# A change to a kernel

A Trainium2 kernel in raw Bass. Each change is traced through the code before it is run; then its result is given, and at the end why.

## The inputs

From the reference program:

~~~python
kernel_name = 'mk_seq_postln_d1_jaxref_r8_1719be'
_drawn_inputs = setup_inputs
def setup_inputs(seed: int=0):
    np.random.seed(seed)
    _w = jnp.asarray
    def _L0_attn_setup():
        import jax, jax.numpy as jnp
        import numpy as np
        import math
        N_HEADS = 16
        WINDOW_SIZE = 128
        DILATION = 4
        def _sparse_mask(S, window, dilation):
            i = jnp.arange(S)[:, None]
            j = jnp.arange(S)[None, :]
            win = (j <= i) & (j >= i - window + 1)
            base = i - window - dilation
            dil = (j <= base) & (jnp.mod(base - j, dilation) == 0)
            return win | dil
        key = jax.random.key(seed)
        k1, k2, k3 = jax.random.split(key, 3)
        B, S, D = (2, 256, 128)
        x = jax.random.normal(k1, (B, S, D), dtype=jnp.float32)
        qkv = 0.01 * jax.random.normal(k2, (3 * D, D), dtype=jnp.float32)
        wo = 0.01 * jax.random.normal(k3, (D, D), dtype=jnp.float32)
        return {'x': x, 'qkv': qkv, 'wo': wo}
    _L0_attn_in = _L0_attn_setup()
    def _L0_ffn_setup():
        import jax, jax.numpy as jnp
        import numpy as np
        NUM_EXPERTS = 8
        TOP_K = 2
        D = 128
        H = 4 * D
        B, S = (4, 256)
        key = jax.random.key(seed)
        ks = jax.random.split(key, 8)
        s = 0.02
        return {'x': jax.random.normal(ks[0], (B, S, D), dtype=jnp.float32), 'gate_w': jax.random.normal(ks[1], (NUM_EXPERTS, D), dtype=jnp.float32) * s, 'gate_b': jnp.zeros((NUM_EXPERTS,), dtype=jnp.float32), 'w1': jax.random.normal(ks[2], (NUM_EXPERTS, D, H), dtype=jnp.float32) * s, 'b1': jnp.zeros((NUM_EXPERTS, H), dtype=jnp.float32), 'w2': jax.random.normal(ks[3], (NUM_EXPERTS, H, D), dtype=jnp.float32) * s, 'b2': jnp.zeros((NUM_EXPERTS, D), dtype=jnp.float32)}
    _L0_ffn_in = _L0_ffn_setup()
    _d = {'L0_attn_x': _L0_attn_in['x'], 'L0_attn_qkv': _L0_attn_in['qkv'], 'L0_attn_wo': _L0_attn_in['wo'], 'L0_ffn_gate_w': _L0_ffn_in['gate_w'], 'L0_ffn_gate_b': _L0_ffn_in['gate_b'], 'L0_ffn_w1': _L0_ffn_in['w1'], 'L0_ffn_b1': _L0_ffn_in['b1'], 'L0_ffn_w2': _L0_ffn_in['w2'], 'L0_ffn_b2': _L0_ffn_in['b2']}
    _x0 = _d['L0_attn_x']
    _d['L0_attn_x'] = jax.random.normal(jax.random.fold_in(jax.random.key(seed), 1), (8, 512, 128), dtype=_x0.dtype)
    del _x0
    return _d
def setup_inputs(seed=0):
    import zlib
    import numpy as np
    out = dict(_drawn_inputs(seed))
    spreads = {'L0_ffn_gate_b': (0.0, 0.1), 'L0_ffn_b1': (0.0, 0.485), 'L0_ffn_b2': (0.0, 0.1)}
    factors = {'L0_attn_qkv': 8.0, 'L0_attn_wo': 8.0}
    for name, (base, spread) in spreads.items():
        noise = np.random.default_rng([zlib.crc32(name.encode()), seed]).standard_normal(out[name].shape)
        drawn = base * np.exp(spread * noise) if base else spread * noise
        out[name] = jnp.asarray(drawn.astype(out[name].dtype))
    for name, factor in factors.items():
        out[name] = (out[name] * factor).astype(out[name].dtype)
    return out
~~~

## The kernel

This version passes the check below. Parts that the changes do not touch are left out, as marked.

~~~python
from contextlib import ExitStack
import concourse.bass as bass
from concourse import mybir
FP32 = mybir.dt.float32
FP32R = mybir.dt.float32r
BF16 = mybir.dt.bfloat16
ALU = mybir.AluOpType
ACT = mybir.ActivationFunctionType
AX = mybir.AxisListType
B, S, D = 8, 512, 128
H, DH = 16, 8
P = 128
NB = S // P
TB = B * NB
WINDOW, DILATION = 128, 4
E, FH = 8, 512
NCH = FH // P
CH = E * NCH
# ... lines 19 to 21 left out
BELOW = -3e38
G = 4
UNITS = 4
SLOTS = G * UNITS
# ... lines 26 to 28 left out
VW = DH + 1
# ... lines 30 to 34 left out
NC3 = 3
PREP = [(0, "xT"), (2, "q"), (3, "k"), (10, "V")]
POST = [(4, "OA"), (6, "OB"), (7, "AT"), (8, "proj"), (12, "yT"), (14, "gate")]
MAXES = [(1, "m1"), (5, "m2"), (9, "m3"), (13, "m0")]
# ... lines 39 to 45 stand in the diff
def is_at(b, n):
    return isinstance(b, int) and b == n
def body_steps(b):
    return BODY_FIRST if is_at(b, 0) else BODY_LAST if is_at(b, B - 1) else BODY_MID
def in_body(b, name):
    k = [n for _, n in body_steps(b)].index(name) + 1
    if is_at(b, 0):
        return len(START) + k
    if is_at(b, B - 1):
# ... lines 55 to 60 stand in the diff
        return in_body(b, name)
    if is_at(b, B - 1):
        return BASE_TAIL + [n for _, n in POST].index(name) + 1
    return in_body(b + 1, name)
# ... lines 65 to 70 stand in the diff
        return 3 * B if is_at(f, B - 1) else 2 + 2 + 3 * f + 1
    k = 1 if name == "wT" else 2
    if is_at(f, 0):
        return k
    if is_at(f, 1):
        return 2 + k
    return 2 + 2 + 3 * (f - 2) + 1 + k
def build(nc, x, qkv, wo, gate_w, gate_b, w1, b1, w2, b2, maskq, maskk, stack_rows, ident, select, out):
    ctx = ExitStack()
    with ctx:
        def sb(name, shape, dt=FP32):
            return ctx.enter_context(nc.sbuf_tensor(name, shape, dt))
        def pb(name):
            return ctx.enter_context(nc.psum_tensor(name, [P, S], FP32))
        def sem(name):
            return ctx.enter_context(nc.semaphore(name))
        QS = sb("QS", [P, 2, H, S], FP32R)
        KS = sb("KS", [P, 2, UNITS, S], FP32R)
        split = sb("split", [P, 4, S], FP32R)
        PR = sb("PR", [P, 2, G, PW])
        VA = sb("VA", [P, 2, NB, H, 2 * VW])
        yT_all = sb("yT_all", [P, B, S])
        logits = sb("logits", [P, TB, E])
        w_all = sb("w_all", [P, TB, 2, E], FP32R)
        W1 = sb("W1", [P, E, FH])
        x_in = sb("x_in", [P, NB, D])
        y = sb("y", [P, NB, D])
        xT = sb("xT", [P, S])
# ... lines 99 to 101 left out
        mask_q = sb("mask_q", [P, S], BF16)
        mask_k = sb("mask_k", [P, S], BF16)
        idf = sb("idf", [P, P])
        idb = sb("idb", [P, P], BF16)
        sel = sb("sel", [2 * E, E, P], FP32R)
        wrows = W1[:, 4, :].rearrange("p (i d) -> p i d", i=4)
        grows = W1[:, 6, 0:P]
        select_in = W1[0:2 * E, 0:2, :].rearrange("j a c -> j (a c)")
        WT = sb("WT", [P, 4, D])
        gwT = sb("gwT", [P, E])
        b1T = sb("b1T", [P, CH])
        b2s = sb("b2s", [2 * E, D])
        gbias = sb("gbias", [P, E])
        rank = sb("rank", [P, E])
        mx = sb("mx", [P, 2, NB, G])
        rec = sb("rec", [P, 2, NB, G, 2])
        stats = sb("stats", [P, NB, 6])
        mean_var = sb("mean_var", [P, NB, 2])
        var_eps = sb("var_eps", [P, NB])
# ... lines 121 to 126 stand in the diff
        ST = [pb(f"ST{i}") for i in range(3)]
        SM = [pb(f"SM{i}") for i in range(2)]
        OP = [pb(f"OP{i}") for i in range(2)]
        SIDE = pb("SIDE")
        HB = ST + [OP[1]]
        OE = SM
# ... lines 133 to 138 stand in the diff
        side_filled, side_drained = sem("side_filled"), sem("side_drained")
        hi_ready, scratch_in, stack_in, mrow_in = sem("hi_ready"), sem("scratch_in"), sem("stack_in"), sem("mrow_in")
        smax_filled, smax_read = sem("smax_filled"), sem("smax_read")
        st_filled, exp_done, masked, pv_done, o_copied = sem("st_filled"), sem("exp_done"), sem("masked"), sem("pv_done"), sem("o_copied")
        norm_step, ln_step, y_ready = sem("norm_step"), sem("ln_step"), sem("y_ready")
        gate_step, gexp_ready, gdiff_ready, kept = sem("gate_step"), sem("gexp_ready"), sem("gdiff_ready"), sem("kept")
        w1_split, w2_split, y_split = sem("w1_split"), sem("w2_split"), sem("y_split")
        h_filled, gelu_done, hhi_done, hlo_done = sem("h_filled"), sem("gelu_done"), sem("hhi_done"), sem("hlo_done")
        w2_done, wb_filled, wb_copied = sem("w2_done"), sem("wb_filled"), sem("wb_copied")
        scaled, added, ff_filled, ff_drained = sem("scaled"), sem("added"), sem("ff_filled"), sem("ff_drained")
        wtok_ready, ff_step, out_in = sem("wtok_ready"), sem("ff_step"), sem("out_in")
        sel_in, sel_ready = sem("sel_in"), sem("sel_ready")
        past_wait = sem("past_wait")
        var_ready, rstd_ready = sem("var_ready"), sem("rstd_ready")
        prf = PR[:, :, :, :].rearrange("p a g c -> p (a g c)")
        hf = [prf[:, S * i:S * (i + 1)] for i in range(4)]
        wb_sb = [prf[:, S * (4 + i):S * (5 + i)] for i in range(2)]
# ... lines 156 to 162 stand in the diff
        STACK_IN = 16 * 2 * G
        SCRATCH_IN = 16 * 6
# ... lines 165 to 174 left out
        def unit_of(b, p, s):
            return (b, p, s) if s < UNITS else (b + 1, 1 - p, s - UNITS)
# ... lines 177 to 188 stand in the diff
            sp.dma_start(b2s[E:2 * E, :], b2[:, :]).then_inc(mask_in, 16)
            sp.dma_start(gbias[:], gate_b.rearrange("(o e) -> o e", o=1).broadcast_to([P, E])).then_inc(mask_in, 16)
            sp.dma_start(select_in, select[:, :]).then_inc(sel_in, 16)
            sp.dma_start(y[:], x_v[0]).then_inc(xres_loaded, 16)
            def m_rows(b, p, s):
                sp.wait_ge(side_drained, side_of(f"m{s}", b))
                for g in range(G):
                    sp.dma_start(QS[32 * g + ROW_M:32 * g + ROW_M + 1, p, G * g + s, :].bitcast(FP32),
                                 m_row[g:g + 1, s % 2, :].bitcast(FP32)).then_inc(mrow_in, 16)
            def stacks(b, p):
                for j, name in enumerate("qk"):
                    sp.wait_ge(side_drained, side_of(name, b))
                    for t, lo in enumerate([(0, 0, 1), (0, 1, 0)][j]):
# ... lines 202 to 207 stand in the diff
                        dst = KS[rows, p, :, :] if j else QS[rows, p, 4 * g:4 * g + 4, :]
                        src = scratch[j].rearrange("(r h) c -> r h c", h=H)[:, 4 * g:4 * g + 4, :]
# ... lines 210 to 216 stand in the diff
            sp.dma_start(x_in[:], x_v[1]).then_inc(x_loaded, 16)
            m_rows(0, 0, 0)
            sp.wait_ge(sel_ready, 1)
            sp.dma_start(W1[:], w1.rearrange("e d f -> d e f")).then_inc(w1_in, 16)
            def body(b, p):
                m_rows(b, p, 1)
                if not is_at(b, B - 1):
                    if not is_at(b, 0):
                        sp.wait_ge(st_filled, b * (SLOTS * NC3))
# ... lines 226 to 228 left out
                    else:
                        sp.wait_ge(stack_in, STACK_IN)
# ... lines 231 to 236 stand in the diff
                if not is_at(b, B - 1):
                    sp.wait_ge(side_filled, side_of("xT", b + 1))
                    own_wait(nc.sync)
# ... lines 240 to 248 stand in the diff
            batches(sp, store)
            sp.wait_ge(out_in, 16 * (B + 1))
            sp.wait_ge(x_loaded, 16 * (B + 1))
            sp.wait_ge(scratch_in, B * SCRATCH_IN + 32)
        @block.gpsimd
        def _(pool):
# ... lines 255 to 261 stand in the diff
            nc.gpsimd.tensor_copy(sel[:].rearrange("j e p -> j (e p)"), select_in).then_inc(sel_ready, 1)
            def mask_own(b, s):
                pool.wait_ge(exp_done, (b * UNITS + s + 1) * (G * NC3))
# ... lines 265 to 272 left out
            def normalise(f):
                power(f)
                pool.wait_ge(rstd_ready, f + 1)
                own_wait(nc.gpsimd)
                for k in range(NB):
                    last = nc.gpsimd.tensor_scalar(y[:, k, :], y[:, k, :], mean_var[:, k, 0:1], rstd[:, k:k + 1],
                                                   ALU.subtract, ALU.mult)
                last.then_inc(y_ready, 1)
            def keep(f):
                pool.wait_ge(side_drained, side_of("yT", f))
                nc.gpsimd.tensor_copy(yT_all[:, bass.ds(f, 1), :].rearrange("p o c -> p (o c)"), T[:, :]).then_inc(kept, 1)
            def body(b, p):
# ... lines 285 to 288 left out
                mask_own(b, 2)
                if not is_at(b, 0):
# ... lines 291 to 298 stand in the diff
                    pool.wait_ge(ff_drained, ff_side_of("b2", f))
                else:
                    pool.wait_ge(added, f * E + e)
                nc.gpsimd.tensor_tensor(acc[p], acc[p], part[e % 2], ALU.add).then_inc(added, 1)
# ... lines 303 to 308 stand in the diff
            power(B - 1 + B)
        @block.scalar
        def _(act):
            def copy_side(dst, src, name, b, scale=None):
                act.wait_ge(side_filled, side_of(name, b))
                if scale is None:
                    return nc.scalar.copy(dst, src)
                return nc.scalar.mul(dst, src, scale)
            def evacuate(name, b, p):
                if name == "xT":
                    copy_side(xT[:], SIDE[:], name, b).then_inc(side_drained, 1)
                elif name in "qk":
                    if not is_at(b, 0):
                        act.wait_ge(scratch_in, b * SCRATCH_IN + 32)
                    copy_side(split[:, 2 * "qk".index(name), :], SIDE[:], name, b).then_inc(hi_ready, 1)
# ... lines 324 to 336 stand in the diff
                    if not (isinstance(u, int) and u < 2):
                        act.wait_ge(mrow_in, (u - 1) * (16 * G))
                    copy_side(m_row[:, s % 2, :], SIDE[0:G, :], name, b, -1.0).then_inc(side_drained, 1)
                elif name == "AT":
                    if not is_at(b, 0):
                        act.wait_ge(kept, b + 1)
# ... lines 343 to 369 stand in the diff
                    s, g = divmod(i, G)
                    u = b * UNITS + s
                    if g == 0 and not (isinstance(u, int) and u < 2):
                        act.wait_ge(pv_done, u - 1)
                    for c in range(NC3):
                        act.wait_ge(st_filled, b * (SLOTS * NC3) + i * NC3 + c + 1)
# ... lines 376 to 378 left out
                        if c == 1:
                            for name in [n for j, n in body_steps(b) if j == i]:
# ... lines 381 to 384 left out
                                else:
                                    evacuate(name, b - 1, 1 - p)
                    if i == 4 and not is_at(b, 0):
# ... lines 388 to 398 stand in the diff
            def hidden_hi(f, m):
                n = f * CH + m
# ... lines 401 to 403 left out
                nc.scalar.copy(KS[:, 0, m % 4, :], hf[m % 4]).then_inc(hhi_done, 1)
            def ff_body(f, p):
                for m in range(CH):
# ... lines 407 to 415 left out
                    if m % NCH == 1:
                        e = m // NCH
                        act.wait_ge(wb_filled, f * E + e + 1)
# ... lines 419 to 427 stand in the diff
        def _(dve):
            for e in range(E):
                nc.vector.memset(rank[:, e:e + 1], float(E - e))
# ... lines 431 to 443 stand in the diff
                def step(ins):
                    k[0] += 1
                    ins.then_inc(sem_, 1)
                    dve.wait_ge(sem_, before + k[0])
                    assert k[0] <= per
                return step
# ... lines 450 to 479 left out
            def post(name, b):
                dve.wait_ge(side_filled, side_of(name, b))
                if name in ("OA", "OB"):
                    half = "OA OB".split().index(name)
                    step = chain(norm_step, b * 2 + half, 1)
                    o = SIDE[:].rearrange("p (k g w) -> p k g w", k=NB, g=G)
                    step(nc.vector.reciprocal(rec[:, half], o[:, :, :, DH:2 * VW:VW]))
                    a = att[:].rearrange("p k (g s d) -> p k g s d", g=G, s=UNITS)
                    for t in range(2):
                        last = nc.vector.tensor_tensor(
                            a[:, :, :, 2 * half + t, :], o[:, :, :, VW * t:VW * t + DH],
                            rec[:, half, :, :, t].unsqueeze(3).broadcast_to([P, NB, G, DH]), ALU.mult)
                    last.then_inc(side_drained, 1)
                elif name == "proj":
                    step = chain(ln_step, b * 2, 2)
                    dve.wait_ge(xres_loaded, (b + 1) * 16)
                    last = nc.vector.tensor_tensor(y[:], SIDE[:].rearrange("p (k d) -> p k d", k=NB), y[:], ALU.add)
                    last.then_inc(side_drained, 1)
                    dve.wait_ge(side_drained, side_of(name, b))
                    bn_stats(y, step)
                    variance(step)
                elif name == "gate":
# ... lines 502 to 539 stand in the diff
                    for c in range(NC3):
                        maxima(0, 0, s, g, c)
            def body(b, p):
                for i in range(SLOTS):
                    s, g = divmod(i, G)
                    for c in range(NC3):
                        if not (is_at(b, B - 1) and s >= 2):
                            maxima(*unit_of(b, p, s + 2), g, c)
                        if c == 1:
                            for name in [n for j, n in body_steps(b) if j == i]:
                                if name in ("q", "k"):
# ... lines 551 to 582 stand in the diff
                if not (is_at(f, 0) and e < 2):
                    dve.wait_ge(added, f * E + e - 1)
                nc.vector.tensor_tensor(part[e % 2], OE[e % 2][:], wb_sb[e % 2], ALU.mult).then_inc(scaled, 1)
            def finish(f, p, steps):
                result = SIDE[:].rearrange("p (k d) -> p k d", k=NB)
                dst = out_sb[p].rearrange("p (k d) -> p k d", k=NB)
                step = chain(ff_step, f * 2 + min(steps), 2)
# ... lines 590 to 601 left out
                if 3 in steps:
                    last.then_inc(ff_drained, 1)
            def ff_body(f, p):
# ... lines 605 to 611 stand in the diff
                    if m % NCH == 3:
                        e = m // NCH - 1
                        if e >= 0:
# ... lines 615 to 620 stand in the diff
                        if m == 18:
                            dve.wait_ge(ff_filled, ff_side_of("wT", f))
                            take_w(f + 1)
                        if m == 26:
# ... lines 625 to 635 stand in the diff
        @block.tensor
        def _(pe):
            mm = nc.tensor.matmul
            def side(name, b):
                pe.wait_ge(side_drained, side_of(name, b) - 1)
            def blocks(k):
                return slice(k * P, (k + 1) * P)
            def side_step(name, b):
                side(name, b)
                if name == "xT":
                    pe.wait_ge(x_loaded, (b + 1) * 16)
                    for k in range(NB):
                        last = nc.tensor.transpose(SIDE[:, blocks(k)], x_in[:, k, :], idf[:])
                elif name in ("q", "k"):
                    last = mm(SIDE[:], WT[:, "qk".index(name), :], xT[:], start=True, stop=True)
# ... lines 651 to 656 stand in the diff
                    for k in range(NB):
                        last = nc.tensor.transpose(SIDE[0:G, blocks(k)], mx[:, s % 2, k, :], idf[:])
                elif name in ("OA", "OB"):
                    half = "OA OB".split().index(name)
                    pe.wait_ge(o_copied, b * 2 + half + 1)
# ... lines 662 to 699 left out
            def outputs(b, p, s, kb):
                pe.wait_ge(masked, (b * UNITS + s) * NB + kb + 1)
                if kb == 0:
                    if s == 0:
                        pe.wait_ge(side_drained, side_of("V", b))
                    if s % 2 == 0 and not is_at(b, 0):
                        pe.wait_ge(o_copied, b * 2 - 1 + s // 2)
                for g in range(G):
                    last = mm(OP[s // 2][32 * g:32 * g + 2 * VW, kb * P:S], VA[:, p, kb, G * g + s, :],
                              PR[:, s % 2, g, OFF[kb]:OFF[kb] + S - kb * P],
                              start=(s % 2 == 0 and kb == 0), stop=(s % 2 == 1 and kb == NB - 1), skip_group_check=True)
                if kb == NB - 1:
                    last.then_inc(pv_done, 1)
            def side_steps_of(b, i):
                for name in [n for j, n in body_steps(b) if j == i]:
                    if name in ("xT", "q", "k", "V", "m0"):
                        side_step(name, b + 1)
                    elif name[0] == "m":
# ... lines 718 to 740 stand in the diff
            def body(b, p):
                for i in range(SLOTS):
                    s, g = divmod(i, G)
                    if g == 0:
                        pe.wait_ge(mrow_in, (b * UNITS + s + 1) * (16 * G))
# ... lines 746 to 753 left out
                    if s:
                        outputs(b, p, s - 1, g)
# ... lines 756 to 767 stand in the diff
                last.then_inc(ff_filled, 1)
            def biases(f, p):
                pe.wait_ge(ff_drained, ff_side_of("b2", f) - 1)
                mm(SIDE[:], b2s[:], wT[:, p, :].bitcast(FP32), start=True, stop=True).then_inc(ff_filled, 1)
            def result(f, p):
                pe.wait_ge(ff_drained, ff_side_of("out", f) - 1)
# ... lines 774 to 777 left out
            def spread(f, p, e):
                if not (is_at(f, 0) and e == 0):
                    pe.wait_ge(wb_copied, f * E + e)
                mm(WB[:], sel[:, e, :], wT[:, p, :], start=True, stop=True).then_inc(wb_filled, 1)
            def first_product(f, p, m):
                e, c = divmod(m, NCH)
# ... lines 784 to 789 stand in the diff
                    pe.wait_ge(gelu_done, n - 3)
                for k, (a, b_) in enumerate(((0, 0), (0, 1), (1, 0))):
# ... lines 792 to 805 left out
            def ff_body(f, p):
                for m in range(CH):
                    if m % NCH == 0:
                        spread(f, p, m // NCH)
                    first_product(f, p, m)
                    if m >= LAG:
# ... lines 812 to 817 stand in the diff
                        if m == 20:
                            weights_T(f + 1, 1 - p)
                        if m == 24:
# ... lines 821 to 827 stand in the diff
            result(B - 1, 1)
def kernel(**inputs):
# ... lines 830 to 850 left out
    data.update(maskq=maskq, maskk=maskk, stack_rows=stack_rows, ident=ident, select=select)
# ... lines 852 to 859 left out
~~~

## The check

Each version is built for the chip and then run in the instruction-level simulator with its race detector on. The run must end, and the outputs must be finite and agree with the reference within bounds. A version can fail by a data race, a semaphore race, a deadlock, NaN or inf, wrong values, a read of memory that it has not written, or a refusal by the build. The simulator fills memory that was never written with NaN and refuses most reads of bytes that still belong to an earlier tile. The race detector takes semaphore waits and drains, with what follows from them, as order. Queue order serves between TensorE's matmuls and transposes, except in the row-tile case below; on another engine it does not order a compute instruction's write after an earlier compute instruction's read, whatever the distance. It also counts as data races, when nothing orders them, two engines on one PSUM bank and 32-partition quadrant, reads included; two matmuls from different row tiles of one tiling mode into one bank and quadrant; and two Pool instructions in which different Q7 cores both read or both write the same 16 partitions, the cores being counted from each operand's start partition. A wait on an engine's compute instruction covers its earlier compute instructions. Most reads of SBUF or PSUM bytes last written under another tensor's name are refused, padding included.

## Change 1, to the kernel above

~~~diff
--- before.py
+++ after.py
@@ -39,7 +39,7 @@
 BODY_FIRST = sorted(PREP + MAXES)
 BODY_MID = sorted(PREP + MAXES + POST)
 BODY_LAST = sorted(MAXES[:3] + POST)
-START = ["w0", "w1", "w2", "w3", "gw", "b1", "xT", "q", "k", "V", "m0"]
+START = ["w", "xT", "q", "k", "V", "gb", "m0"]
 BASE_MID = len(START) + len(BODY_FIRST)
 BASE_LAST = BASE_MID + len(BODY_MID) * (B - 2)
 BASE_TAIL = BASE_LAST + len(BODY_LAST)
@@ -55,6 +55,8 @@
         return BASE_LAST + k
     return BASE_MID + len(BODY_MID) * (b - 1) + k
 def side_of(name, b):
+    if name in ("w", "gb"):
+        return START.index(name) + 1
     if name in ("xT", "q", "k", "V", "m0"):
         return START.index(name) + 1 if is_at(b, 0) else in_body(b - 1, name)
     if name in ("m1", "m2", "m3"):
@@ -65,6 +67,14 @@
 FF_POST = [(10, "out")]
 FF_PREP = [(20, "wT"), (24, "b2")]
 FINISH_AT = [12, 13, 16, 17]
+FF_TAIL = [(2, "OA"), (4, "OB"), (6, "AT"), (8, "proj"), (15, "yT"), (17, "gate")]
+GATE_AT = [21, 23, 25, 29]
+GATE_EXP_AT = 26
+W1_AT = 8
+GATE_SLOTS = [12, 12, 12, 14]
+GATE_EXP_SLOT = 13
+GATES = [(0, (B - 2) * NB), ((B - 2) * NB, B * NB)]
+GATE_STEPS = [5, 3, 4, 8]
 LAG = 3
 def ff_side_of(name, f):
     if name == "out":
@@ -121,6 +131,7 @@
         rstd = sb("rstd", [P, NB])
         minus_half = sb("minus_half", [P, NB])
         gs = sb("gs", [P, 8, TB])
+        gt = sb("gt", [P, 5, TB, E])
         w_tok = sb("w_tok", [P, NB, 2, E])
         wT = sb("wT", [2 * E, 2, S], FP32R)
         m_row = wT[0:G, :, :]
@@ -133,6 +144,7 @@
         WB = OP[0]
         scratch = nc.dram_tensor("scratch", [2, ROWS * H, S], FP32, kind="Internal").ap()
         const_in, mask_in, w1_in = sem("const_in"), sem("mask_in"), sem("w1_in")
+        gb_in, va_zero = sem("gb_in"), sem("va_zero")
         x_loaded, xres_loaded = sem("x_loaded"), sem("xres_loaded")
         w2_in = [sem(f"w2_in{e}") for e in range(E)]
         cleared_dve, cleared_pool, idb_ready = sem("cleared_dve"), sem("cleared_pool"), sem("idb_ready")
@@ -156,7 +168,7 @@
         part = [prf[:, S * (6 + i):S * (7 + i)] for i in range(2)]
         acc = [prf[:, S * (8 + i):S * (9 + i)] for i in range(2)]
         out_sb = [prf[:, S * (10 + i):S * (11 + i)] for i in range(2)]
-        W2 = [prf[:, S * (12 + e):S * (13 + e)].rearrange("p (c d) -> p c d", c=NCH) for e in range(E)]
+        W2 = [W1[:, e, :].rearrange("p (c d) -> p c d", c=NCH) for e in range(E)]
         block = ctx.enter_context(nc.Block())
         x_v = x.rearrange("b (k p) d -> b p k d", p=P)
         out_v = out.rearrange("b (k p) d -> b p k d", p=P)
@@ -177,12 +189,12 @@
         @block.sync
         def _(sp):
             sp.dma_start(idf[:], ident[:, :]).then_inc(const_in, 16)
+            sp.dma_start(x_in[:], x_v[0]).then_inc(x_loaded, 16)
             for i in range(3):
                 sp.dma_start(wrows[:, i, :], qkv[i * D:(i + 1) * D, :]).then_inc(const_in, 16)
             sp.dma_start(wrows[:, 3, :], wo[:, :]).then_inc(const_in, 16)
-            sp.dma_start(grows[0:E, :], gate_w[:, :]).then_inc(const_in, 16)
-            sp.dma_start(grows[32:64, :], b1.rearrange("e (c p) -> (e c) p", p=P)).then_inc(const_in, 16)
-            sp.dma_start(x_in[:], x_v[0]).then_inc(x_loaded, 16)
+            sp.dma_start(grows[0:E, :], gate_w[:, :]).then_inc(gb_in, 16)
+            sp.dma_start(grows[32:64, :], b1.rearrange("e (c p) -> (e c) p", p=P)).then_inc(gb_in, 16)
             sp.dma_start(mask_q[:], maskq[:, :]).then_inc(mask_in, 16)
             sp.dma_start(mask_k[:], maskk[:, :]).then_inc(mask_in, 16)
             sp.dma_start(b2s[0:E, :], b2[:, :]).then_inc(mask_in, 16)
@@ -202,6 +214,8 @@
                         sp.dma_start(scratch[j, P * t:P * (t + 1)],
                                      split[:, 2 * j + lo, :].bitcast(FP32)).then_inc(scratch_in, 16)
                 sp.wait_ge(scratch_in, (b + 1) * SCRATCH_IN + 32)
+                if is_at(b, 0):
+                    sp.wait_ge(cleared_dve, 1)
                 for j in range(2):
                     for g in range(G):
                         rows = slice(32 * g, 32 * g + ROWS)
@@ -210,7 +224,6 @@
                         sp.dma_start(dst.bitcast(FP32), src).then_inc(stack_in, 16)
             for j in range(2):
                 sp.dma_start(scratch[j, 3 * P:ROWS * H], stack_rows[j]).then_inc(scratch_in, 16)
-            sp.wait_ge(cleared_dve, 1)
             stacks(0, 0)
             sp.wait_ge(cleared_pool, 1)
             sp.wait_ge(side_filled, side_of("xT", 0))
@@ -231,6 +244,10 @@
                     stacks(b + 1, 1 - p)
                 m_rows(b, p, 2)
                 m_rows(b, p, 3)
+                if is_at(b, B - 1):
+                    for e in range(E):
+                        sp.wait_ge(w1_split, 2 * (e + 1))
+                        sp.dma_start(W2[e], w2[e].rearrange("(c p) d -> p c d", p=P)).then_inc(w2_in[e], 16)
                 if not is_at(b, 0):
                     sp.wait_ge(side_filled, side_of("yT", b - 1))
                     sp.dma_start(y[:], at_batch(x_v, b)).then_inc(xres_loaded, 16)
@@ -240,9 +257,6 @@
                     sp.dma_start(x_in[:], at_batch(x_v, (b + 2) % B)).then_inc(x_loaded, 16)
                     m_rows(b + 1, 1 - p, 0)
             batches(sp, body)
-            sp.wait_ge(pv_done, B * UNITS)
-            for e in range(E):
-                sp.dma_start(W2[e], w2[e].rearrange("(c p) d -> p c d", p=P)).then_inc(w2_in[e], 16)
             def store(f, p):
                 sp.wait_ge(ff_drained, ff_side_of("out", f))
                 sp.dma_start(at_batch(out_v, f), out_sb[p].rearrange("p (k d) -> p k d", k=NB)).then_inc(out_in, 16)
@@ -255,7 +269,11 @@
             nc.gpsimd.sem_inc(kept, 1)
             nc.gpsimd.sem_inc(out_in, 16)
             nc.gpsimd.memset(KS[:, 1].bitcast(FP32), 0.0)
-            nc.gpsimd.memset(VA[:], 0.0)
+            nc.gpsimd.memset(VA[:], 0.0).then_inc(va_zero, 1)
+            pool.wait_ge(va_zero, 1)
+            for p in range(2):
+                for t in range(2):
+                    nc.gpsimd.memset(VA[:, p, :, t::2, VW * t + DH:VW * (t + 1)], 1.0)
             nc.gpsimd.memset(minus_half[:], -0.5)
             nc.gpsimd.memset(QS[:, 1].bitcast(FP32), 0.0).then_inc(cleared_pool, 1)
             pool.wait_ge(sel_in, 16)
@@ -291,8 +309,6 @@
                     keep(b - 1)
                 mask_own(b, 3)
             batches(pool, body)
-            normalise(B - 1)
-            keep(B - 1)
             def add(f, p, e):
                 pool.wait_ge(scaled, f * E + e + 1)
                 if e == 0:
@@ -303,6 +319,10 @@
             def ff_body(f, p):
                 for e in range(E):
                     add(f, p, e)
+                    if is_at(f, 0) and e == 0:
+                        normalise(B - 1)
+                    if is_at(f, 0) and e == 2:
+                        keep(B - 1)
                     if e == 1 and not is_at(f, 0):
                         power(f - 1 + B)
             batches(pool, ff_body)
@@ -324,13 +344,15 @@
                 elif name == "V":
                     if is_at(b, 0):
                         act.wait_ge(cleared_pool, 1)
-                        act.wait_ge(cleared_dve, 1)
                     elif not is_at(b, 1):
                         act.wait_ge(pv_done, (b - 1) * UNITS)
                     src = SIDE[:].rearrange("p (k h t d) -> p k h t d", k=NB, t=2, d=DH)
                     for t in range(2):
                         last = copy_side(VA[:, p, :, t::2, VW * t:VW * t + DH], src[:, :, :, t, :], name, b)
                     last.then_inc(side_drained, 1)
+                elif name == "gb":
+                    copy_side(gwT[:], SIDE[:, 0:E], name, b)
+                    copy_side(b1T[:], SIDE[:, E:E + CH], name, b).then_inc(side_drained, 1)
                 elif name[0] == "m":
                     s = int(name[1])
                     u = b * UNITS + s
@@ -343,27 +365,20 @@
                     copy_side(T[:], SIDE[:], name, b).then_inc(side_drained, 1)
                 elif name == "yT":
                     copy_side(T[:], SIDE[:], name, b).then_inc(side_drained, 1)
-            def gate_exp():
-                act.wait_ge(gdiff_ready, 1)
-                nc.scalar.activation(gs[:, 5, :], gs[:, 4, :], ACT.Exp).then_inc(gexp_ready, 1)
+            def gate_exp(late):
+                blocks = slice(*GATES[late])
+                act.wait_ge(gdiff_ready, late + 1)
+                nc.scalar.activation(gs[:, 5, blocks], gs[:, 4, blocks], ACT.Exp).then_inc(gexp_ready, 1)
             def copy_o(b, half):
                 act.wait_ge(pv_done, b * UNITS + 2 * half + 2)
                 if not is_at(b, 0):
                     act.wait_ge(side_filled, side_of("OA" if half == 0 else "OB", b - 1))
                 nc.scalar.copy(O_sb[:, half, :], OP[half][:]).then_inc(o_copied, 1)
-            for i in range(4):
-                act.wait_ge(side_filled, i + 1)
-                src = SIDE[:, 0:D]
-                if i < 2:
-                    src = src.rearrange("p (h d) -> p d h", h=H)
-                    nc.scalar.copy(WT[:, i, :].rearrange("p (d h) -> p d h", h=H), src).then_inc(side_drained, 1)
-                else:
-                    nc.scalar.copy(WT[:, i, :], src).then_inc(side_drained, 1)
-            act.wait_ge(side_filled, 5)
-            nc.scalar.copy(gwT[:], SIDE[:, 0:E]).then_inc(side_drained, 1)
-            act.wait_ge(side_filled, 6)
-            nc.scalar.copy(b1T[:], SIDE[:, 0:CH]).then_inc(side_drained, 1)
-            for name in START[6:]:
+            act.wait_ge(side_filled, 1)
+            nc.scalar.copy(WT[:, 0:2, :].rearrange("p i (d h) -> p i d h", h=H),
+                           SIDE[:, 0:2 * D].rearrange("p (i h d) -> p i d h", i=2, h=H))
+            nc.scalar.copy(WT[:, 2:4, :], SIDE[:, 2 * D:4 * D].rearrange("p (i d) -> p i d", i=2)).then_inc(side_drained, 1)
+            for name in START[1:]:
                 evacuate(name, 0, 0)
             def body(b, p):
                 for i in range(SLOTS):
@@ -388,11 +403,9 @@
                         copy_o(b - 1, 1)
                     if i == 12:
                         copy_o(b, 0)
+                    if i == GATE_EXP_SLOT and is_at(b, B - 1):
+                        gate_exp(0)
             batches(act, body)
-            copy_o(B - 1, 1)
-            for _, name in POST:
-                evacuate(name, B - 1, 1)
-            gate_exp()
             def copy_wT(f, p):
                 act.wait_ge(ff_filled, ff_side_of("wT", f))
                 nc.scalar.copy(wT[:, p, :], SIDE[0:2 * E, :]).then_inc(ff_drained, 1)
@@ -419,9 +432,16 @@
                         if not (is_at(f, 0) and e < 2):
                             act.wait_ge(scaled, f * E + e - 1)
                         nc.scalar.copy(wb_sb[e % 2], WB[:]).then_inc(wb_copied, 1)
+                    if is_at(f, 0):
+                        for name in [n for j, n in FF_TAIL if j == m and n in ("AT", "yT")]:
+                            evacuate(name, B - 1, 1)
+                        if m == GATE_EXP_AT:
+                            gate_exp(1)
                     if m == 21 and not is_at(f, B - 1):
                         copy_wT(f + 1, 1 - p)
+            act.wait_ge(mrow_in, B * UNITS * (16 * G))
             copy_wT(0, 0)
+            copy_o(B - 1, 1)
             batches(act, ff_body)
             hidden_hi(B - 1, CH - 1)
         @block.vector
@@ -431,13 +451,8 @@
             nc.vector.memset(KS[:, 0].bitcast(FP32), 0.0)
             nc.vector.memset(OP[0][:], 0.0)
             nc.vector.memset(OP[1][:], 0.0)
-            nc.vector.memset(QS[:, 0].bitcast(FP32), 0.0)
-            dve.wait_ge(cleared_pool, 1)
-            for p in range(2):
-                for t in range(2):
-                    last = nc.vector.memset(VA[:, p, :, t::2, VW * t + DH:VW * (t + 1)], 1.0)
-            last.then_inc(cleared_dve, 1)
-            dve.wait_ge(const_in, 16 * 7)
+            nc.vector.memset(QS[:, 0, 0:8].bitcast(FP32), 0.0)
+            dve.wait_ge(const_in, 16 * 5)
             nc.vector.tensor_copy(idb[:], idf[:]).then_inc(idb_ready, 1)
             def chain(sem_, before, per):
                 k = [0]
@@ -502,38 +517,84 @@
                     nc.vector.tensor_tensor(
                         logits[:, bass.ds(b * NB, NB), :], SIDE[:, 0:NB * E].rearrange("p (k e) -> p k e", k=NB),
                         gbias[:, :].unsqueeze(1).broadcast_to([P, NB, E]), ALU.add).then_inc(side_drained, 1)
-            def gate():
-                step = chain(gate_step, 0, 20)
+            def gate(late, stage):
+                lo_, hi_ = GATES[late]
+                n = hi_ - lo_
+                step = chain(gate_step, late * sum(GATE_STEPS) + sum(GATE_STEPS[:stage]), GATE_STEPS[stage])
                 V = nc.vector
-                gt = [prf[:, S * 4 + TB * E * i:S * 4 + TB * E * (i + 1)].rearrange("p (k e) -> p k e", e=E) for i in range(5)]
-                wide = lambda a: a.unsqueeze(2).broadcast_to([P, TB, E])
-                ranks = rank[:, :].unsqueeze(1).broadcast_to([P, TB, E])
-                dve.wait_ge(side_drained, side_of("gate", B - 1))
-                dve.wait_ge(pv_done, B * UNITS)
-                step(V.tensor_reduce(gs[:, 0, :], logits[:], AX.X, ALU.max))
-                step(V.tensor_tensor(gt[0], logits[:], wide(gs[:, 0, :]), ALU.is_equal))
-                step(V.tensor_tensor(gt[1], gt[0], ranks, ALU.mult))
-                step(V.tensor_reduce(gs[:, 1, :], gt[1], AX.X, ALU.max))
-                step(V.tensor_tensor(gt[2], gt[1], wide(gs[:, 1, :]), ALU.is_equal))
-                step(V.tensor_scalar_mul(gt[1], gt[2], BELOW))
-                step(V.tensor_tensor(gt[0], gt[1], logits[:], ALU.add))
-                step(V.tensor_reduce(gs[:, 2, :], gt[0], AX.X, ALU.max))
-                V.tensor_tensor(gs[:, 4, :], gs[:, 2, :], gs[:, 0, :], ALU.subtract).then_inc(gdiff_ready, 1)
-                step(V.tensor_tensor(gt[1], gt[0], wide(gs[:, 2, :]), ALU.is_equal))
-                step(V.tensor_tensor(gt[3], gt[1], ranks, ALU.mult))
-                step(V.tensor_reduce(gs[:, 3, :], gt[3], AX.X, ALU.max))
-                step(V.tensor_tensor(gt[4], gt[3], wide(gs[:, 3, :]), ALU.is_equal))
-                dve.wait_ge(gexp_ready, 1)
-                step(V.tensor_scalar_add(gs[:, 6, :], gs[:, 5, :], 1.0))
-                step(V.reciprocal(gs[:, 7, :], gs[:, 6, :]))
-                step(V.tensor_tensor(gs[:, 6, :], gs[:, 5, :], gs[:, 7, :], ALU.mult))
-                step(V.tensor_tensor(gt[0], gt[2], wide(gs[:, 7, :]), ALU.mult))
-                step(V.tensor_tensor(gt[1], gt[4], wide(gs[:, 6, :]), ALU.mult))
-                step(V.tensor_tensor(gt[3], gt[0], gt[1], ALU.add))
-                step(V.tensor_copy(w_all[:, :, 0, :], gt[3]))
-                step(V.tensor_tensor(w_all[:, :, 1, :], gt[3], w_all[:, :, 0, :].bitcast(FP32), ALU.subtract))
+                logit, w = logits[:, lo_:hi_], w_all[:, lo_:hi_]
+                best, best_rank, second, second_rank, diff, ex, a, b_ = [gs[:, i, lo_:hi_] for i in range(8)]
+                t = [gt[:, i, lo_:hi_] for i in range(5)]
+                wide = lambda x_: x_.unsqueeze(2).broadcast_to([P, n, E])
+                ranks = rank[:, :].unsqueeze(1).broadcast_to([P, n, E])
+                if stage == 0:
+                    dve.wait_ge(side_drained, side_of("gate", B - 1 if late else B - 3))
+                    step(V.tensor_reduce(best, logit, AX.X, ALU.max))
+                    step(V.tensor_tensor(t[0], logit, wide(best), ALU.is_equal))
+                    step(V.tensor_tensor(t[1], t[0], ranks, ALU.mult))
+                    step(V.tensor_reduce(best_rank, t[1], AX.X, ALU.max))
+                    step(V.tensor_tensor(t[2], t[1], wide(best_rank), ALU.is_equal))
+                if stage == 1:
+                    step(V.tensor_scalar_mul(t[1], t[2], BELOW))
+                    step(V.tensor_tensor(t[0], t[1], logit, ALU.add))
+                    step(V.tensor_reduce(second, t[0], AX.X, ALU.max))
+                    V.tensor_tensor(diff, second, best, ALU.subtract).then_inc(gdiff_ready, 1)
+                if stage == 2:
+                    step(V.tensor_tensor(t[1], t[0], wide(second), ALU.is_equal))
+                    step(V.tensor_tensor(t[3], t[1], ranks, ALU.mult))
+                    step(V.tensor_reduce(second_rank, t[3], AX.X, ALU.max))
+                    step(V.tensor_tensor(t[4], t[3], wide(second_rank), ALU.is_equal))
+                if stage == 3:
+                    dve.wait_ge(gexp_ready, late + 1)
+                    step(V.tensor_scalar_add(a, ex, 1.0))
+                    step(V.reciprocal(b_, a))
+                    step(V.tensor_tensor(a, ex, b_, ALU.mult))
+                    step(V.tensor_tensor(t[0], t[2], wide(b_), ALU.mult))
+                    step(V.tensor_tensor(t[1], t[4], wide(a), ALU.mult))
+                    step(V.tensor_tensor(t[3], t[0], t[1], ALU.add))
+                    step(V.tensor_copy(w[:, :, 0, :], t[3]))
+                    step(V.tensor_tensor(w[:, :, 1, :], t[3], w[:, :, 0, :].bitcast(FP32), ALU.subtract))
+            def take_w(f):
+                dve.wait_ge(kept, f + 2)
+                nc.vector.tensor_copy(w_tok[:].rearrange("p k t e -> p (k t e)"),
+                                      w_all[:, bass.ds(f * NB, NB)].bitcast(FP32).rearrange("p k t e -> p (k t e)")).then_inc(wtok_ready, 1)
+            def yT_of(f):
+                return yT_all[:, bass.ds(f, 1), :].rearrange("p o c -> p (o c)")
+            def split_y(f, p):
+                nc.vector.tensor_copy(split[:, 2 * p, :], yT_of(f)).then_inc(y_split, 1)
+                dve.wait_ge(y_split, f * 2 + 1)
+                nc.vector.tensor_tensor(split[:, 2 * p + 1, :], yT_of(f), split[:, 2 * p, :].bitcast(FP32),
+                                        ALU.subtract).then_inc(y_split, 1)
+            def split_weights(j, e):
+                done = (w1_split, w2_split)[j]
+                w = W1[:, e, :]
+                nc.vector.tensor_copy(QS[:, j, 2 * e, :], w).then_inc(done, 1)
+                dve.wait_ge(done, 2 * e + 1)
+                nc.vector.tensor_tensor(QS[:, j, 2 * e + 1, :], w, QS[:, j, 2 * e, :].bitcast(FP32),
+                                        ALU.subtract).then_inc(done, 1)
+            def split_w1(e):
+                dve.wait_ge(w1_in, 16)
+                dve.wait_ge(st_filled, (B - 1) * (SLOTS * NC3))
+                split_weights(0, e)
+            def split_w2(e):
+                dve.wait_ge(w2_in[e], 16)
+                dve.wait_ge(st_filled, B * (SLOTS * NC3))
+                split_weights(1, e)
+            def prepare_experts(i):
+                if W1_AT <= i < W1_AT + E // 2:
+                    for e in range(2):
+                        split_w1(2 * (i - W1_AT) + e)
+                for stage in range(4):
+                    if GATE_SLOTS[stage] == i:
+                        gate(0, stage)
+                if i == SLOTS - 1:
+                    take_w(0)
+                    dve.wait_ge(scratch_in, B * SCRATCH_IN + 32)
+                    split_y(0, 0)
             low_part("q", 0)
+            nc.vector.memset(QS[:, 0, 8:12].bitcast(FP32), 0.0)
             low_part("k", 0)
+            nc.vector.memset(QS[:, 0, 12:16].bitcast(FP32), 0.0).then_inc(cleared_dve, 1)
             dve.wait_ge(mask_in, 16 * 5)
             for s in range(2):
                 for g in range(G):
@@ -551,32 +612,12 @@
                                     low_part(name, b + 1)
                                 elif name in ("OA", "OB", "proj", "gate"):
                                     post(name, b - 1)
+                    if is_at(b, B - 1):
+                        prepare_experts(i)
             batches(dve, body)
-            for name in ("OA", "OB", "proj", "gate"):
-                post(name, B - 1)
-            def take_w(f):
-                dve.wait_ge(kept, f + 2)
-                nc.vector.tensor_copy(w_tok[:].rearrange("p k t e -> p (k t e)"),
-                                      w_all[:, bass.ds(f * NB, NB)].bitcast(FP32).rearrange("p k t e -> p (k t e)")).then_inc(wtok_ready, 1)
-            def yT_of(f):
-                return yT_all[:, bass.ds(f, 1), :].rearrange("p o c -> p (o c)")
-            def split_y(f, p):
-                nc.vector.tensor_copy(split[:, 2 * p, :], yT_of(f)).then_inc(y_split, 1)
-                dve.wait_ge(y_split, f * 2 + 1)
-                nc.vector.tensor_tensor(split[:, 2 * p + 1, :], yT_of(f), split[:, 2 * p, :].bitcast(FP32),
-                                        ALU.subtract).then_inc(y_split, 1)
             def start_sum(f, p):
                 dve.wait_ge(ff_filled, ff_side_of("b2", f))
                 nc.vector.tensor_tensor(acc[p], SIDE[:], yT_of(f), ALU.add).then_inc(ff_drained, 1)
-            def split_w(e):
-                if e == 0:
-                    dve.wait_ge(w1_in, 16)
-                dve.wait_ge(w2_in[e], 16)
-                for j, w, done in ((0, W1[:, e, :], w1_split), (1, prf[:, S * (12 + e):S * (13 + e)], w2_split)):
-                    nc.vector.tensor_copy(QS[:, j, 2 * e, :], w).then_inc(done, 1)
-                    dve.wait_ge(done, 2 * e + 1)
-                    nc.vector.tensor_tensor(QS[:, j, 2 * e + 1, :], w, QS[:, j, 2 * e, :].bitcast(FP32),
-                                            ALU.subtract).then_inc(done, 1)
             def weigh(f, e):
                 dve.wait_ge(w2_done, f * CH + (e + 1) * NCH)
                 dve.wait_ge(wb_copied, f * E + e + 1)
@@ -605,7 +646,7 @@
                 for m in range(CH):
                     n = f * CH + m
                     if is_at(f, 0) and m % NCH == 0 and m // NCH + 1 < E:
-                        split_w(m // NCH + 1)
+                        split_w2(m // NCH + 1)
                     dve.wait_ge(hhi_done, n + 1)
                     nc.vector.tensor_tensor(KS[:, 1, m % 4, :], hf[m % 4], KS[:, 0, m % 4, :].bitcast(FP32),
                                             ALU.subtract).then_inc(hlo_done, 1)
@@ -615,6 +656,12 @@
                             weigh(f, e)
                         elif not is_at(f, 0):
                             weigh(f - 1, E - 1)
+                    if is_at(f, 0):
+                        for name in [n for j, n in FF_TAIL if j == m and n in ("OA", "OB", "proj", "gate")]:
+                            post(name, B - 1)
+                        for stage in range(4):
+                            if GATE_AT[stage] == m:
+                                gate(1, stage)
                     if m in FINISH_AT and not is_at(f, 0):
                         finish(f - 1, 1 - p, [FINISH_AT.index(m)])
                     if not is_at(f, B - 1):
@@ -625,11 +672,9 @@
                             start_sum(f + 1, 1 - p)
                         if m == 28:
                             split_y(f + 1, 1 - p)
-            gate()
-            take_w(0)
-            split_y(0, 0)
-            split_w(0)
+            dve.wait_ge(pv_done, B * UNITS - 1)
             start_sum(0, 0)
+            split_w2(0)
             batches(dve, ff_body)
             weigh(B - 1, E - 1)
             finish(B - 1, 1, [0, 1, 2, 3])
@@ -651,6 +696,10 @@
                 elif name == "V":
                     for k in range(NB):
                         last = mm(SIDE[:, blocks(k)], xT[:, blocks(k)], WT[:, 2, :], start=True, stop=True)
+                elif name == "gb":
+                    pe.wait_ge(gb_in, 16 * 2)
+                    nc.tensor.transpose(SIDE[:, 0:E], grows[0:E, :], idf[0:E, 0:E])
+                    last = nc.tensor.transpose(SIDE[:, E:E + CH], grows[32:32 + CH, :], idf[32:32 + CH, 32:32 + CH])
                 elif name[0] == "m":
                     s = int(name[1])
                     pe.wait_ge(smax_read, (b * UNITS + s + 1) * (G * NC3))
@@ -718,23 +767,19 @@
                         side_step(name, b)
                     else:
                         side_step(name, b - 1)
-            pe.wait_ge(const_in, 16 * 7)
+            pe.wait_ge(const_in, 16 * 5)
             for i in range(4):
-                if i:
-                    pe.wait_ge(side_drained, i)
-                nc.tensor.transpose(SIDE[:, 0:D], wrows[:, i, :], idf[:]).then_inc(side_filled, 1)
-            pe.wait_ge(side_drained, 4)
-            nc.tensor.transpose(SIDE[:, 0:E], grows[0:E, :], idf[0:E, 0:E]).then_inc(side_filled, 1)
-            pe.wait_ge(side_drained, 5)
-            nc.tensor.transpose(SIDE[:, 0:CH], grows[32:32 + CH, :], idf[32:32 + CH, 32:32 + CH]).then_inc(side_filled, 1)
-            for name in START[6:10]:
+                last = nc.tensor.transpose(SIDE[:, blocks(i)], wrows[:, i, :], idf[:])
+            last.then_inc(side_filled, 1)
+            for name in START[1:6]:
                 side_step(name, 0)
             pe.wait_ge(stack_in, STACK_IN)
             for s in range(2):
                 for g in range(G):
                     for c in range(NC3):
                         scores_for_max(0, 0, s, g, c)
-            side_step("m0", 0)
+                if s == 0:
+                    side_step("m0", 0)
             pe.wait_ge(mask_in, 16 * 5)
             pe.wait_ge(idb_ready, 1)
             pe.wait_ge(cleared_dve, 1)
@@ -756,12 +801,13 @@
                     elif not is_at(b, 0):
                         outputs(b - 1, 1 - p, UNITS - 1, g)
             batches(pe, body)
-            for kb in range(NB):
-                outputs(B - 1, 1, UNITS - 1, kb)
-            for _, name in POST:
-                side_step(name, B - 1)
             def weights_T(f, p):
-                pe.wait_ge(ff_drained, ff_side_of("wT", f) - 1)
+                if is_at(f, 0):
+                    pe.wait_ge(side_drained, BASE_TAIL)
+                else:
+                    pe.wait_ge(ff_drained, ff_side_of("wT", f) - 1)
+                if is_at(f, 1):
+                    pe.wait_ge(side_drained, side_of("gate", B - 1))
                 pe.wait_ge(wtok_ready, f + 1)
                 for k in range(NB):
                     last = nc.tensor.transpose(SIDE[0:2 * E, blocks(k)], w_tok[:, k].rearrange("p t e -> p (t e)"), idf[:])
@@ -784,6 +830,8 @@
                 n = f * CH + m
                 if m == 0:
                     pe.wait_ge(y_split, (f + 1) * 2)
+                if is_at(f, 0) and m == 3:
+                    pe.wait_ge(o_copied, B * 2)
                 if is_at(f, 0) and c == 0:
                     pe.wait_ge(w1_split, 2 * (e + 1))
                 if not (isinstance(n, int) and n < 4):
@@ -812,6 +860,11 @@
                         second_product(f, m - LAG)
                     elif not is_at(f, 0):
                         second_product(f - 1, CH + m - LAG)
+                    if is_at(f, 0):
+                        for name in [n for j, n in FF_TAIL if j == m]:
+                            if name == FF_TAIL[0][1]:
+                                pe.wait_ge(ff_drained, ff_side_of("b2", 0))
+                            side_step(name, B - 1)
                     if m == 10 and not is_at(f, 0):
                         result(f - 1, 1 - p)
                     if not is_at(f, B - 1):
@@ -821,7 +874,12 @@
                             biases(f + 1, 1 - p)
             weights_T(0, 0)
             biases(0, 0)
+            for kb in range(NB):
+                outputs(B - 1, 1, UNITS - 1, kb)
             pe.wait_ge(sel_ready, 1)
+            pe.wait_ge(o_copied, B * 2 - 1)
+            pe.wait_ge(exp_done, B * (SLOTS * NC3))
+            pe.wait_ge(smax_read, B * (SLOTS * NC3))
             batches(pe, ff_body)
             for m in range(CH - LAG, CH):
                 second_product(B - 1, m)
~~~

### Trace

**Step 1. Inventory in diff order.**
- START becomes `["w", "xT", "q", "k", "V", "gb", "m0"]`; `side_of` gets "w" and "gb". This touches side_filled and side_drained counts and the BASE_* values.
- New slot tables FF_TAIL, GATE_AT, GATE_SLOTS, GATES and GATE_STEPS.
- New SBUF tile gt [P,5,TB,E], 5·32·8·4 = 5120 bytes per partition; new semaphores gb_in and va_zero.
- W2 moves from prf to W1[:, e, :].
- SP: x_in load moves earlier, gate_w and b1 count on gb_in, the cleared_dve wait moves into stacks, W2 loads go into the last body.
- Pool: the VA ones memsets move here; normalise and keep of batch B-1 move into ff_body.
- ACT: one "w" evacuation, a "gb" evacuation, gate_exp in two halves, tail steps in ff_body.
- DVE: QS[:,0] memset in pieces, gate in stages, split_w1 and split_w2, prepare_experts, tail posts in ff_body.
- PE: four weight transposes share SIDE, gb transposes share SIDE, m0 moves between score rounds, tail side steps in ff_body, extra waits before the experts.

**Step 2. Side counts.** "w" is 1, xT 2, q 3, k 4, V 5, gb 6, m0 7. PE runs w, then `START[1:6]`, then m0, so fills come in that order. `side(name, b)` waits for side_of − 1. ACT runs `START[1:]`; q and k are completed by low_part on DVE. `name in "qk"` is false for "gb". BASE_MID follows len(START). The counts agree.

**Step 3. "w".** `pe.wait_ge(const_in, 16 * 5)` covers idf and four wrows loads, five in all. Four K=128 transposes write columns 0–127, 128–255, 256–383, 384–511 of SIDE, all on the full array, so TensorE queue order serves. ACT's first copy rearranges (h d) to (d h) for i = 0, 1, its second is plain and increments; the increment covers the earlier copy. This closes.

**Step 4. "gb".** The new code:
`nc.tensor.transpose(SIDE[:, 0:E], grows[0:E, :], idf[0:E, 0:E])`
`last = nc.tensor.transpose(SIDE[:, E:E + CH], grows[32:32 + CH, :], idf[32:32 + CH, 32:32 + CH])`
E = 8, CH = 32. The first contracts over partitions 0–7, the second over partitions 32–63. Outputs are [128, 8] and [128, 32], both in bank SIDE, all four quadrants. Are the two ordered? The Trainium skill's TensorE page takes the row tile from where the operands start in SBUF: row 0 for the first, row 32 for the second. Both contractions fit a 32-row tile, so this is one tiling mode with two row tiles.

The removed code had `pe.wait_ge(side_drained, 5)` between these two, so the first had been completed and copied before the second issued. Now no wait stands between them: `pe.wait_ge(gb_in, 16 * 2)` precedes both, and only the second carries the side_filled increment. Disjoint columns do not help. The Trainium skill's PSUM page says different row tiles may not access the same bank at the same time, and that software must keep them apart. The check counts exactly this pair, with queue order excepted across row tiles. This is a PSUM conflict at start-up.

The one doubt is whether the K=8 transpose at partition 0 is given a 32-row tile or a larger one; the tile is not printed. Rounding 8 rows up to the 32-row unit gives the same mode as the second.

**Step 5. W1 reuse at start.** Could the expert load overwrite grows before gb reads it? SP's m_rows(0,0,0) waits for side_drained 7, past gb's 6, and then sel_ready. Closed by those two waits.

**Step 6. Clears.** VA zero then ones: `pool.wait_ge(va_zero, 1)` orders them; cleared_pool comes after both and ACT's V waits on it. QS[:,0] pieces and KS[:,0] precede cleared_dve; stacks(0,0) waits on it only after the scratch writes, and DVE reaches it after low_part "k", which needs nothing from the stack loads. No cycle.

**Step 7. m0 between rounds.** After s=0, PE has issued 12 score pieces; m0 waits for smax_read 12, which DVE reaches once mask_in is 80. None of the five mask_in loads depends on m0. It proceeds.

**Step 8. Last body.** At i = 8–11 split_w1 writes QS[:,0], after `st_filled >= (B-1)*48`; batch 7 uses p = 1, so the half is free. SP loads W2[e] into W1[:,e] after w1_split 2(e+1), i.e. after both reads of that slice; split_w2 waits for w2_in[e]. QS[:,1] is overwritten only after st_filled 384, all scores. Gate stage 0–2 at i=12 covers logits blocks 0–23 (batches 0–5, drained at B-3's gate); gate_exp at 13 waits for gdiff_ready 1; stage 3 at 14 waits for gexp_ready 1. take_w(0) needs kept 2, met by the initial increment and keep(0).

**Step 9. Tail in the expert phase.** acc and hf lie in the low part of prf while the last outputs still read PR slot 1. PW is left out, so the exact split cannot be checked; `dve.wait_ge(pv_done, B * UNITS - 1)` frees slot 0 for start_sum. WB is OP[0], guarded by o_copied 15; HB[3] is OP[1], guarded at m == 3 by o_copied 16. weights_T(0) waits for BASE_TAIL; OA at m=2 waits for the drained b2; weights_T(1) waits for the drained gate. ACT's wT copy waits for every mrow_in before overwriting m_row's bytes.

First trip for a cycle: Pool add(0) needs DVE's weigh at m=7, proj is at m=8, normalise follows, PE yT at m=15; Pool's keep comes after add(2), whose weigh is at DVE m=15. take_w(1) at m=18 waits for kept 3, long reached. No cycle appears. gate(1) stages at 21, 23, 25, 29 with exp at 26 follow the gate post at m=17, and late weights are first taken for f=6.

**Step 10. Forecast.** No deadlock or count fault is found in the printed lines. The gb pair is met at start-up on every schedule, as nothing between the two transposes waits: two row tiles write bank SIDE in the same quadrants. The remaining doubt is the tile size given to the 8-row transpose. A data race is expected to be reported first.

Verdict before the run: it fails with a data race (chance of passing: 23 in 100).

### Result

The version failed with a data race.

~~~text
PsumBankConflict: PSUM bank conflict (core 0): PE WRITE(SIDE) and the earlier PE WRITE(SIDE) both use PSUM bank 7, partitions 0-31, and nothing orders them: the earlier instruction is PE instruction #15 and engine PE is only synchronized with PE instructions through #14. PSUM collision: two Tensor Engine matmuls from different row tiles (stationary operands at SBUF partitions 0 and 32, tiling mode 32x128) write the same PSUM bank quadrant (partitions 0-127 and 0-127) without ordering. The PE array runs different row tiles of one tiling mode concurrently; on trn2 this is NRT error 1004 (PSUM_COLLISION) at 4 or more fp32 columns per matmul and silently wrong sums at 1-2 columns.
Prior Instruction I-4771 :  PE Matmult wait:S[gb_in]>=32 out=[dt.float32@SIDE_set:[[512, 128], [1, 8]]] in=[dt.float32@idf_set:[[128, 8], [1, 8]], dt.float32@W1_set+3072:[[4096, 8], [1, 128]]] start_tensor_calc=True stop_tensor_calc=True is_transpose=True tile_size=(32, 128) tile_position=(0, 0) 
Current Instruction I-4772 :  PE Matmult out=[dt.float32@SIDE_set+8:[[512, 128], [1, 32]]] in=[dt.float32@idf_set+4128:[[128, 32], [1, 32]], dt.float32@W1_set+134144:[[4096, 32], [1, 128]]] start_tensor_calc=True stop_tensor_calc=True is_transpose=True tile_size=(32, 128) tile_position=(32, 0)  update:S[side_filled]++1
~~~

## Trying a fix

Step 4 found this fault: instructions I-4771 and I-4772 are the "gb" transposes, at tile positions (0, 0) and (32, 0) in mode 32x128, both writing SIDE. Stacking the 32 b1 rows directly after the 8 gate rows lets one transpose replace both, without another wait.

~~~diff
--- before.py
+++ after.py
@@ -195,5 +195,5 @@
             sp.dma_start(wrows[:, 3, :], wo[:, :]).then_inc(const_in, 16)
             sp.dma_start(grows[0:E, :], gate_w[:, :]).then_inc(gb_in, 16)
-            sp.dma_start(grows[32:64, :], b1.rearrange("e (c p) -> (e c) p", p=P)).then_inc(gb_in, 16)
+            sp.dma_start(grows[E:E + CH, :], b1.rearrange("e (c p) -> (e c) p", p=P)).then_inc(gb_in, 16)
             sp.dma_start(mask_q[:], maskq[:, :]).then_inc(mask_in, 16)
             sp.dma_start(mask_k[:], maskk[:, :]).then_inc(mask_in, 16)
@@ -699,6 +699,5 @@
                 elif name == "gb":
                     pe.wait_ge(gb_in, 16 * 2)
-                    nc.tensor.transpose(SIDE[:, 0:E], grows[0:E, :], idf[0:E, 0:E])
-                    last = nc.tensor.transpose(SIDE[:, E:E + CH], grows[32:32 + CH, :], idf[32:32 + CH, 32:32 + CH])
+                    last = nc.tensor.transpose(SIDE[:, 0:E + CH], grows[0:E + CH, :], idf[0:E + CH, 0:E + CH])
                 elif name[0] == "m":
                     s = int(name[1])
~~~

One transpose over loaded partitions 0 to 39 writes SIDE columns 0 to 39: gate in 0 to 7, b1 in 8 to 39, where ACT already reads them. No second row tile remains, and gb_in, side_filled and side_drained keep their counts. Forty rows should be accepted as one operand starting at partition 0. The main risk is a later fault in the moved tail or the staged gate, which the early stop hid; the traced waits there appear closed. Chance of passing: 77 in 100.

The patched version passed the check.

The run confirms that one 40-row transpose at partition 0 is accepted and that no fault hid behind the first; it was not run on a chip. The patch cures the fault: the second row tile is gone. It adds no wait and keeps the shared "gb" fill, giving up only the b1 rows' own place at partitions 32 to 63. No other printed place needs mending.

## Why change 1 failed

The deciding rule is in the stated check and in the Trainium skill's PSUM page: matmuls from different row tiles of one tiling mode may not access one bank and quadrant at once, and TensorE queue order does not keep them apart. Disjoint columns do not help.

Before the change `pe.wait_ge(side_drained, 5)` stood between the same two row tiles; packing both into one fill dropped it.

A chip would be harmed: the PSUM page measured error 1004 at four or more fp32 columns, and these write 8 and 32.

The trace in hindsight. Step 4 decided it and holds. Its open doubt, whether the 8-row transpose gets a 32-row tile, is settled by the tile size (32, 128) on both instructions. Step 6's claim that low_part "needs nothing from the stack loads" rests on left-out lines, and step 9 says itself that PW is left out; the patched version's pass is consistent with both.

To carry over. When transposes or matmuls write one PSUM bank and quadrant and the wait between them goes, compare the start partitions of their operands and their tile sizes: contractions of at most 32 rows at partitions 0 and 32 with the same tile size, here (32, 128), are different row tiles of one tiling mode, which TensorE queue order does not keep apart, even at disjoint columns.
